# First version of a hand-synchronised DLRM tower: table lookups by one-hot matmul, three-part bf16 Gram matrices and an fp32 MLP

A Trainium2 kernel in raw Bass, reviewed for correctness before it was run.

## The reference

~~~python
import numpy as np
import jax
import jax.numpy as jnp
def _softmax(x, axis=-1):
    return jax.nn.softmax(x, axis=axis)
def _gelu(x):
    return jax.nn.gelu(x, approximate=True)
def _silu(x):
    return jax.nn.silu(x)
def _sigmoid(x):
    return jax.nn.sigmoid(x)
def _layernorm(x, axis=-1, eps=1e-05):
    m = jnp.mean(x, axis=axis, keepdims=True)
    v = jnp.var(x, axis=axis, keepdims=True)
    return (x - m) / jnp.sqrt(v + eps)
def _scatter_add(tgt, idx, src, axis=0):
    return tgt.at[idx].add(src)
def _segment_sum(src, seg, n):
    return jax.ops.segment_sum(src, seg, n)
kernel_name = 'mk_dlrm_tower_d1_rec_r8_f8b1e9'
def setup_inputs(seed: int=0):
    np.random.seed(seed)
    _w = jnp.asarray
    def _rec_inputs():
        import jax
        import jax.numpy as jnp
        _tk = jax.random.key(seed)
        dense_ctx = jax.random.normal(jax.random.fold_in(_tk, 190), (512, 16), jnp.float32)
        ids = jnp.stack([jax.random.randint(jax.random.fold_in(_tk, 200 + f), (512,), 0, v, jnp.int32) for f, v in enumerate([1250, 1000, 125000, 125000, 1250, 1000, 1250, 1000, 125000, 1000, 12500, 1250, 125000, 125000, 12500, 1000, 125000, 1000, 12500, 125000, 1000, 1250, 125000, 1250, 1250, 125000, 1000, 12500, 1250, 12500, 125000, 1000, 12500, 12500, 12500, 1000, 125000, 125000, 125000, 12500, 1250, 12500, 1250, 1250, 12500, 1250, 1250, 1250, 1000, 1000])], axis=1)
        tbl_0 = 0.05 * jax.random.normal(jax.random.fold_in(_tk, 500 + 0), (1250, 16), jnp.float32)
        tbl_1 = 0.05 * jax.random.normal(jax.random.fold_in(_tk, 500 + 1), (1000, 16), jnp.float32)
        tbl_2 = 0.05 * jax.random.normal(jax.random.fold_in(_tk, 500 + 2), (125000, 16), jnp.float32)
        tbl_3 = 0.05 * jax.random.normal(jax.random.fold_in(_tk, 500 + 3), (125000, 16), jnp.float32)
        tbl_4 = 0.05 * jax.random.normal(jax.random.fold_in(_tk, 500 + 4), (1250, 16), jnp.float32)
        tbl_5 = 0.05 * jax.random.normal(jax.random.fold_in(_tk, 500 + 5), (1000, 16), jnp.float32)
        tbl_6 = 0.05 * jax.random.normal(jax.random.fold_in(_tk, 500 + 6), (1250, 16), jnp.float32)
        tbl_7 = 0.05 * jax.random.normal(jax.random.fold_in(_tk, 500 + 7), (1000, 16), jnp.float32)
        tbl_8 = 0.05 * jax.random.normal(jax.random.fold_in(_tk, 500 + 8), (125000, 16), jnp.float32)
        tbl_9 = 0.05 * jax.random.normal(jax.random.fold_in(_tk, 500 + 9), (1000, 16), jnp.float32)
        tbl_10 = 0.05 * jax.random.normal(jax.random.fold_in(_tk, 500 + 10), (12500, 16), jnp.float32)
        tbl_11 = 0.05 * jax.random.normal(jax.random.fold_in(_tk, 500 + 11), (1250, 16), jnp.float32)
        tbl_12 = 0.05 * jax.random.normal(jax.random.fold_in(_tk, 500 + 12), (125000, 16), jnp.float32)
        tbl_13 = 0.05 * jax.random.normal(jax.random.fold_in(_tk, 500 + 13), (125000, 16), jnp.float32)
        tbl_14 = 0.05 * jax.random.normal(jax.random.fold_in(_tk, 500 + 14), (12500, 16), jnp.float32)
        tbl_15 = 0.05 * jax.random.normal(jax.random.fold_in(_tk, 500 + 15), (1000, 16), jnp.float32)
        tbl_16 = 0.05 * jax.random.normal(jax.random.fold_in(_tk, 500 + 16), (125000, 16), jnp.float32)
        tbl_17 = 0.05 * jax.random.normal(jax.random.fold_in(_tk, 500 + 17), (1000, 16), jnp.float32)
        tbl_18 = 0.05 * jax.random.normal(jax.random.fold_in(_tk, 500 + 18), (12500, 16), jnp.float32)
        tbl_19 = 0.05 * jax.random.normal(jax.random.fold_in(_tk, 500 + 19), (125000, 16), jnp.float32)
        tbl_20 = 0.05 * jax.random.normal(jax.random.fold_in(_tk, 500 + 20), (1000, 16), jnp.float32)
        tbl_21 = 0.05 * jax.random.normal(jax.random.fold_in(_tk, 500 + 21), (1250, 16), jnp.float32)
        tbl_22 = 0.05 * jax.random.normal(jax.random.fold_in(_tk, 500 + 22), (125000, 16), jnp.float32)
        tbl_23 = 0.05 * jax.random.normal(jax.random.fold_in(_tk, 500 + 23), (1250, 16), jnp.float32)
        tbl_24 = 0.05 * jax.random.normal(jax.random.fold_in(_tk, 500 + 24), (1250, 16), jnp.float32)
        tbl_25 = 0.05 * jax.random.normal(jax.random.fold_in(_tk, 500 + 25), (125000, 16), jnp.float32)
        tbl_26 = 0.05 * jax.random.normal(jax.random.fold_in(_tk, 500 + 26), (1000, 16), jnp.float32)
        tbl_27 = 0.05 * jax.random.normal(jax.random.fold_in(_tk, 500 + 27), (12500, 16), jnp.float32)
        tbl_28 = 0.05 * jax.random.normal(jax.random.fold_in(_tk, 500 + 28), (1250, 16), jnp.float32)
        tbl_29 = 0.05 * jax.random.normal(jax.random.fold_in(_tk, 500 + 29), (12500, 16), jnp.float32)
        tbl_30 = 0.05 * jax.random.normal(jax.random.fold_in(_tk, 500 + 30), (125000, 16), jnp.float32)
        tbl_31 = 0.05 * jax.random.normal(jax.random.fold_in(_tk, 500 + 31), (1000, 16), jnp.float32)
        tbl_32 = 0.05 * jax.random.normal(jax.random.fold_in(_tk, 500 + 32), (12500, 16), jnp.float32)
        tbl_33 = 0.05 * jax.random.normal(jax.random.fold_in(_tk, 500 + 33), (12500, 16), jnp.float32)
        tbl_34 = 0.05 * jax.random.normal(jax.random.fold_in(_tk, 500 + 34), (12500, 16), jnp.float32)
        tbl_35 = 0.05 * jax.random.normal(jax.random.fold_in(_tk, 500 + 35), (1000, 16), jnp.float32)
        tbl_36 = 0.05 * jax.random.normal(jax.random.fold_in(_tk, 500 + 36), (125000, 16), jnp.float32)
        tbl_37 = 0.05 * jax.random.normal(jax.random.fold_in(_tk, 500 + 37), (125000, 16), jnp.float32)
        tbl_38 = 0.05 * jax.random.normal(jax.random.fold_in(_tk, 500 + 38), (125000, 16), jnp.float32)
        tbl_39 = 0.05 * jax.random.normal(jax.random.fold_in(_tk, 500 + 39), (12500, 16), jnp.float32)
        tbl_40 = 0.05 * jax.random.normal(jax.random.fold_in(_tk, 500 + 40), (1250, 16), jnp.float32)
        tbl_41 = 0.05 * jax.random.normal(jax.random.fold_in(_tk, 500 + 41), (12500, 16), jnp.float32)
        tbl_42 = 0.05 * jax.random.normal(jax.random.fold_in(_tk, 500 + 42), (1250, 16), jnp.float32)
        tbl_43 = 0.05 * jax.random.normal(jax.random.fold_in(_tk, 500 + 43), (1250, 16), jnp.float32)
        tbl_44 = 0.05 * jax.random.normal(jax.random.fold_in(_tk, 500 + 44), (12500, 16), jnp.float32)
        tbl_45 = 0.05 * jax.random.normal(jax.random.fold_in(_tk, 500 + 45), (1250, 16), jnp.float32)
        tbl_46 = 0.05 * jax.random.normal(jax.random.fold_in(_tk, 500 + 46), (1250, 16), jnp.float32)
        tbl_47 = 0.05 * jax.random.normal(jax.random.fold_in(_tk, 500 + 47), (1250, 16), jnp.float32)
        tbl_48 = 0.05 * jax.random.normal(jax.random.fold_in(_tk, 500 + 48), (1000, 16), jnp.float32)
        tbl_49 = 0.05 * jax.random.normal(jax.random.fold_in(_tk, 500 + 49), (1000, 16), jnp.float32)
        _rk = jax.random.fold_in(_tk, 7)
        W_top1 = 0.0283866 * jax.random.normal(jax.random.fold_in(_tk, 801), (1241, 512), jnp.float32)
        W_top2 = 0.0441942 * jax.random.normal(jax.random.fold_in(_tk, 802), (512, 256), jnp.float32)
        W_top3 = 0.0625 * jax.random.normal(jax.random.fold_in(_tk, 803), (256, 1), jnp.float32)
        b_top1 = jnp.zeros((512,), jnp.float32)
        b_top2 = jnp.zeros((256,), jnp.float32)
        return (dense_ctx, ids, tbl_0, tbl_1, tbl_2, tbl_3, tbl_4, tbl_5, tbl_6, tbl_7, tbl_8, tbl_9, tbl_10, tbl_11, tbl_12, tbl_13, tbl_14, tbl_15, tbl_16, tbl_17, tbl_18, tbl_19, tbl_20, tbl_21, tbl_22, tbl_23, tbl_24, tbl_25, tbl_26, tbl_27, tbl_28, tbl_29, tbl_30, tbl_31, tbl_32, tbl_33, tbl_34, tbl_35, tbl_36, tbl_37, tbl_38, tbl_39, tbl_40, tbl_41, tbl_42, tbl_43, tbl_44, tbl_45, tbl_46, tbl_47, tbl_48, tbl_49, W_top1, b_top1, W_top2, b_top2, W_top3)
    dense_ctx, ids, tbl_0, tbl_1, tbl_2, tbl_3, tbl_4, tbl_5, tbl_6, tbl_7, tbl_8, tbl_9, tbl_10, tbl_11, tbl_12, tbl_13, tbl_14, tbl_15, tbl_16, tbl_17, tbl_18, tbl_19, tbl_20, tbl_21, tbl_22, tbl_23, tbl_24, tbl_25, tbl_26, tbl_27, tbl_28, tbl_29, tbl_30, tbl_31, tbl_32, tbl_33, tbl_34, tbl_35, tbl_36, tbl_37, tbl_38, tbl_39, tbl_40, tbl_41, tbl_42, tbl_43, tbl_44, tbl_45, tbl_46, tbl_47, tbl_48, tbl_49, W_top1, b_top1, W_top2, b_top2, W_top3 = _rec_inputs()
    def _L0_rec_setup():
        import jax, jax.numpy as jnp
        import numpy as np
        _NUM_FIELDS = 50
        _I_IDX, _J_IDX = np.triu_indices(_NUM_FIELDS, k=1)
        key = jax.random.key(seed)
        x = jax.random.normal(key, (2048, _NUM_FIELDS, 16), dtype=jnp.float32)
        return {'x': x}
    _L0_rec_all = _L0_rec_setup()
    _L0_rec_in = {k: v for k, v in _L0_rec_all.items() if k in ()}
    del _L0_rec_all
    return {'dense_ctx': dense_ctx, 'ids': ids, 'tbl_0': tbl_0, 'tbl_1': tbl_1, 'tbl_2': tbl_2, 'tbl_3': tbl_3, 'tbl_4': tbl_4, 'tbl_5': tbl_5, 'tbl_6': tbl_6, 'tbl_7': tbl_7, 'tbl_8': tbl_8, 'tbl_9': tbl_9, 'tbl_10': tbl_10, 'tbl_11': tbl_11, 'tbl_12': tbl_12, 'tbl_13': tbl_13, 'tbl_14': tbl_14, 'tbl_15': tbl_15, 'tbl_16': tbl_16, 'tbl_17': tbl_17, 'tbl_18': tbl_18, 'tbl_19': tbl_19, 'tbl_20': tbl_20, 'tbl_21': tbl_21, 'tbl_22': tbl_22, 'tbl_23': tbl_23, 'tbl_24': tbl_24, 'tbl_25': tbl_25, 'tbl_26': tbl_26, 'tbl_27': tbl_27, 'tbl_28': tbl_28, 'tbl_29': tbl_29, 'tbl_30': tbl_30, 'tbl_31': tbl_31, 'tbl_32': tbl_32, 'tbl_33': tbl_33, 'tbl_34': tbl_34, 'tbl_35': tbl_35, 'tbl_36': tbl_36, 'tbl_37': tbl_37, 'tbl_38': tbl_38, 'tbl_39': tbl_39, 'tbl_40': tbl_40, 'tbl_41': tbl_41, 'tbl_42': tbl_42, 'tbl_43': tbl_43, 'tbl_44': tbl_44, 'tbl_45': tbl_45, 'tbl_46': tbl_46, 'tbl_47': tbl_47, 'tbl_48': tbl_48, 'tbl_49': tbl_49, 'W_top1': W_top1, 'b_top1': b_top1, 'W_top2': W_top2, 'b_top2': b_top2, 'W_top3': W_top3}
def reference(dense_ctx, ids, tbl_0, tbl_1, tbl_2, tbl_3, tbl_4, tbl_5, tbl_6, tbl_7, tbl_8, tbl_9, tbl_10, tbl_11, tbl_12, tbl_13, tbl_14, tbl_15, tbl_16, tbl_17, tbl_18, tbl_19, tbl_20, tbl_21, tbl_22, tbl_23, tbl_24, tbl_25, tbl_26, tbl_27, tbl_28, tbl_29, tbl_30, tbl_31, tbl_32, tbl_33, tbl_34, tbl_35, tbl_36, tbl_37, tbl_38, tbl_39, tbl_40, tbl_41, tbl_42, tbl_43, tbl_44, tbl_45, tbl_46, tbl_47, tbl_48, tbl_49, W_top1, b_top1, W_top2, b_top2, W_top3):
    import jax
    import jax.numpy as jnp
    def _L0_rec_ref(x):
        import jax, jax.numpy as jnp
        import numpy as np
        _NUM_FIELDS = 50
        _I_IDX, _J_IDX = np.triu_indices(_NUM_FIELDS, k=1)
        gram = jnp.einsum('bid,bjd->bij', x, x)
        return gram[:, _I_IDX, _J_IDX]
    e = jnp.stack([tbl_0[ids[:, 0]], tbl_1[ids[:, 1]], tbl_2[ids[:, 2]], tbl_3[ids[:, 3]], tbl_4[ids[:, 4]], tbl_5[ids[:, 5]], tbl_6[ids[:, 6]], tbl_7[ids[:, 7]], tbl_8[ids[:, 8]], tbl_9[ids[:, 9]], tbl_10[ids[:, 10]], tbl_11[ids[:, 11]], tbl_12[ids[:, 12]], tbl_13[ids[:, 13]], tbl_14[ids[:, 14]], tbl_15[ids[:, 15]], tbl_16[ids[:, 16]], tbl_17[ids[:, 17]], tbl_18[ids[:, 18]], tbl_19[ids[:, 19]], tbl_20[ids[:, 20]], tbl_21[ids[:, 21]], tbl_22[ids[:, 22]], tbl_23[ids[:, 23]], tbl_24[ids[:, 24]], tbl_25[ids[:, 25]], tbl_26[ids[:, 26]], tbl_27[ids[:, 27]], tbl_28[ids[:, 28]], tbl_29[ids[:, 29]], tbl_30[ids[:, 30]], tbl_31[ids[:, 31]], tbl_32[ids[:, 32]], tbl_33[ids[:, 33]], tbl_34[ids[:, 34]], tbl_35[ids[:, 35]], tbl_36[ids[:, 36]], tbl_37[ids[:, 37]], tbl_38[ids[:, 38]], tbl_39[ids[:, 39]], tbl_40[ids[:, 40]], tbl_41[ids[:, 41]], tbl_42[ids[:, 42]], tbl_43[ids[:, 43]], tbl_44[ids[:, 44]], tbl_45[ids[:, 45]], tbl_46[ids[:, 46]], tbl_47[ids[:, 47]], tbl_48[ids[:, 48]], tbl_49[ids[:, 49]]], axis=1)
    z = _L0_rec_ref(e)
    z = z.reshape(z.shape[0], -1)
    h = jnp.concatenate([z, dense_ctx], axis=1)
    h = jnp.maximum(h @ W_top1 + b_top1, 0.0)
    h = jnp.maximum(h @ W_top2 + b_top2, 0.0)
    y = h @ W_top3
    return y
_drawn_inputs = setup_inputs
def setup_inputs(seed=0):
    import zlib
    import numpy as np
    out = dict(_drawn_inputs(seed))
    spreads = {'b_top1': (0.0, 0.1), 'b_top2': (0.0, 0.1)}
    factors = {'tbl_0': 5.13,
     'tbl_1': 5.061,
     'tbl_2': 4.221,
     'tbl_3': 4.486,
     'tbl_4': 4.085,
     'tbl_5': 4.774,
     'tbl_6': 4.427,
     'tbl_7': 4.308,
     'tbl_8': 4.889,
     'tbl_9': 4.574,
     'tbl_10': 4.596,
     'tbl_11': 4.637,
     'tbl_12': 4.364,
     'tbl_13': 4.296,
     'tbl_14': 4.35,
     'tbl_15': 4.396,
     'tbl_16': 5.224,
     'tbl_17': 4.528,
     'tbl_18': 4.871,
     'tbl_19': 4.985,
     'tbl_20': 4.469,
     'tbl_21': 4.611,
     'tbl_22': 4.906,
     'tbl_23': 4.81,
     'tbl_24': 4.66,
     'tbl_25': 4.732,
     'tbl_26': 4.729,
     'tbl_27': 5.081,
     'tbl_28': 4.82,
     'tbl_29': 4.872,
     'tbl_30': 4.892,
     'tbl_31': 5.635,
     'tbl_32': 4.716,
     'tbl_33': 5.016,
     'tbl_34': 5.505,
     'tbl_35': 4.528,
     'tbl_36': 4.685,
     'tbl_37': 4.58,
     'tbl_38': 4.507,
     'tbl_39': 4.288,
     'tbl_40': 4.394,
     'tbl_41': 4.72,
     'tbl_42': 4.435,
     'tbl_43': 4.634,
     'tbl_44': 4.763,
     'tbl_45': 4.579,
     'tbl_46': 4.737,
     'tbl_47': 4.239,
     'tbl_48': 4.576,
     'tbl_49': 4.592}
    for name, (base, spread) in spreads.items():
        noise = np.random.default_rng([zlib.crc32(name.encode()), seed]).standard_normal(out[name].shape)
        drawn = base * np.exp(spread * noise) if base else spread * noise
        out[name] = jnp.asarray(drawn.astype(out[name].dtype))
    for name, factor in factors.items():
        out[name] = (out[name] * factor).astype(out[name].dtype)
    return out
~~~

## The kernel

A first version; none has passed the check yet.

The kernel computes the whole recommendation tower on one core with explicit semaphores. The 26 small tables are held in SBUF, split into three bf16 parts and looked up by one-hot matmuls, while the 24 large tables are gathered by indirect DMA and turned on the tensor engine. Gram matrices per sample are formed from six part products, which restores near-fp32 accuracy. The upper triangle is then packed into 12 slots that match a host-permuted `W_top1`, and a three-layer fp32 MLP follows.

~~~python
import concourse.bass as bass
from concourse import mybir
from contextlib import ExitStack
BATCH = 512
FIELDS = 50
DIM = 16
P = 128
TILES = BATCH // P
HIDDEN1, HIDDEN2 = 512, 256
ROWS = [1250, 1000, 125000, 125000, 1250, 1000, 1250, 1000, 125000, 1000, 12500, 1250, 125000, 125000, 12500,
        1000, 125000, 1000, 12500, 125000, 1000, 1250, 125000, 1250, 1250, 125000, 1000, 12500, 1250, 12500,
        125000, 1000, 12500, 12500, 12500, 1000, 125000, 125000, 125000, 12500, 1250, 12500, 1250, 1250, 12500,
        1250, 1250, 1250, 1000, 1000]
HI = 125
SMALL = [f for f in range(FIELDS) if ROWS[f] == 1250] + [f for f in range(FIELDS) if ROWS[f] == 1000]
BIG = [f for f in range(FIELDS) if ROWS[f] > 1250]
ORDER = SMALL + BIG
NS, NB = len(SMALL), len(BIG)
PAIRS = NS // 2
LO = [ROWS[f] // HI for f in SMALL]
LO_AT = [sum(LO[:s]) for s in range(NS + 1)]
PARTS = 3
K3 = PARTS * DIM
LEFT = [0, 1, 2, 0, 0, 1]
RIGHT = [0, 1, 0, 2, 1, 0]
KG = DIM * len(LEFT)
G12 = 12
SLOTS = 12
RECT_AT = {1: 0, 2: 12, 3: 36}
TRI_AT = 72
LAST_AT = 116
DENSE_AT, DENSE_SLOT = 72, 11
FINAL_AT = 88
SLOT_ROWS = [128] * 8 + [116] * 3 + [FINAL_AT + 1]
SPF = 8
FILLS = P // SPF
OH_RING = 8
ID_RING = 3
SPLIT_CHUNKS = [(0, 2), (2, 5), (5, 9), (9, PAIRS)]
def dlrm_tower(nc, a, out):
    f32, bf16, fp16, i32 = mybir.dt.float32, mybir.dt.bfloat16, mybir.dt.float16, mybir.dt.int32
    ALU = mybir.AluOpType
    ACT = mybir.ActivationFunctionType
    ctx = ExitStack()
    with ctx:
        def sb(name, shape, dt):
            return ctx.enter_context(nc.sbuf_tensor(name, shape, dt))
        def pb(name, shape, dt):
            return ctx.enter_context(nc.psum_tensor(name, shape, dt))
        def sem(name):
            return ctx.enter_context(nc.semaphore(name))
        id_scratch = nc.dram_tensor("id_scratch", (NS, BATCH), fp16, kind="Internal").ap()
        ids = sb("ids", [P, TILES, FIELDS], i32)
        ids_h = sb("ids_h", [P, TILES, NS], fp16)
        id_rows = sb("id_rows", [NS, BATCH], fp16)
        id_all = sb("id_all", [HI, ID_RING, 2, BATCH], fp16)
        iota_i = sb("iota_i", [HI, 18], i32)
        iota_f = sb("iota_f", [HI, 18], f32)
        ident = sb("ident", [P, P], f32)
        ident_b = sb("ident_b", [P, P], bf16)
        ident_h = sb("ident_h", [P, P], fp16)
        gram_mem = sb("gram_mem", [P, FIELDS * P], f32)
        gram = gram_mem[0:FIELDS, :].rearrange("i (j b) -> i j b", b=P)
        tbl = gram_mem[0:HI, 0:LO_AT[NS] * DIM].rearrange("p (l d) -> p l d", d=DIM)
        w1 = sb("w1", [P, SLOTS, HIDDEN1], f32)
        tbl3 = w1[0:HI, :, :].rearrange("p s n -> p (s n)")[:, 0:LO_AT[NS] * K3 // 2].bitcast(bf16)
        tbl3 = tbl3.rearrange("p (l k) -> p l k", k=K3)
        onehot = sb("onehot", [HI, OH_RING, BATCH], bf16)
        emb = sb("emb", [P, 2, NB, DIM], f32)
        emb3 = sb("emb3", [P, 2, NB, K3], bf16)
        lhs = sb("lhs", [KG, TILES, FIELDS, P], bf16)
        rhs = sb("rhs", [KG, TILES, FIELDS, P], bf16)
        z = sb("z", [P, SLOTS, P], f32)
        dense = sb("dense", [P, TILES, DIM], f32)
        dense_t = sb("dense_t", [DIM, BATCH], f32)
        w2 = sb("w2", [P, HIDDEN1 // P, HIDDEN2], f32)
        vec = sb("vec", [8, P], f32)
        vec_t = sb("vec_t", [P, 8], f32)
        h1 = sb("h1", [P, HIDDEN1 // P, P], f32)
        h2 = sb("h2", [P, HIDDEN2 // P, P], f32)
        y = sb("y", [P, TILES], f32)
        ps_look = [pb(f"ps_look{i}", [P, BATCH], f32) for i in range(2)]
        ps_tr = [pb(f"ps_tr{i}", [P, 1024], bf16) for i in range(2)]
        ps_gram = [pb(f"ps_gram{i}", [P, SPF, 64], f32) for i in range(2)]
        ps_h1 = pb("ps_h1", [P, HIDDEN1 // P, P], f32)
        ps_h2 = pb("ps_h2", [P, 512], f32)
        ps_ids = ps_tr[0][0:NS, 0:BATCH].bitcast(fp16)
        ps_dense = ps_h1[0:DIM, :, :]
        ps_vec = ps_h2[:, 0:8]
        ids_in = sem("ids_in")
        tbl_in = [sem(f"tbl_in{c}") for c in range(len(SPLIT_CHUNKS))]
        w1_in, w2_in, vec_in, dense_in = sem("w1_in"), sem("w2_in"), sem("vec_in"), sem("dense_in")
        ident_zero, ident_ok, ident_b_ok = sem("ident_zero"), sem("ident_ok"), sem("ident_b_ok")
        ident_h_ok = sem("ident_h_ok")
        iota_ok, iota_f_ok = sem("iota_ok"), sem("iota_f_ok")
        ids_h_ok, ids_turned, id_rows_ok = sem("ids_h_ok"), sem("ids_turned"), sem("id_rows_ok")
        id_scratch_ok = sem("id_scratch_ok")
        id_all_in = [sem(f"id_all_in{i}") for i in range(ID_RING)]
        pair_compared = sem("pair_compared")
        high_ok, rest_ok, mid_ok, tbl3_ok = sem("high_ok"), sem("rest_ok"), sem("mid_ok"), sem("tbl3_ok")
        onehot_ok, onehot_used = sem("onehot_ok"), sem("onehot_used")
        looked_up, look_copied = sem("looked_up"), sem("look_copied")
        rows_in = [sem(f"rows_in{t}") for t in range(TILES)]
        e_high, e_rest, e_mid, emb3_ok = sem("e_high"), sem("e_rest"), sem("e_mid"), sem("emb3_ok")
        turned, turned_copied = sem("turned"), sem("turned_copied")
        small_ops = [sem(f"small_ops{i}") for i in range(2)]
        big_ops = [sem(f"big_ops{i}") for i in range(TILES)]
        gram_ok = sem("gram_ok")
        gram_out_act, gram_out_dve = sem("gram_out_act"), sem("gram_out_dve")
        z_in = sem("z_in")
        dense_turned, dense_t_ok, vec_turned, vec_t_ok = (sem("dense_turned"), sem("dense_t_ok"),
                                                          sem("vec_turned"), sem("vec_t_ok"))
        layer1, h1_ok, layer2, h2_ok = sem("layer1"), sem("h1_ok"), sem("layer2"), sem("h2_ok")
        layer3, y_ok, out_ok = sem("layer3"), sem("y_ok"), sem("out_ok")
        moves = [(RECT_AT[g], 12 * g, 0, 12, 0, 12 * g) for g in (1, 2, 3)]
        moves += [(TRI_AT + 11 * g, 11, 0, 11, 12 * g, 12 * g + 1) for g in range(4)]
        moves += [(LAST_AT, 12, 2 * q, 2, 12 * q, 48) for q in range(4)]
        moves += [(FINAL_AT, 1, DENSE_SLOT, 1, 48, 49)]
        Z_COUNT = 16 * (len(moves) + 1)
        copies = [(0, 48, 0, 16), (0, 64, 0, 32), (1, 0, 0, 32), (1, 32, 0, 16), (1, 48, 32, 16),
                  (1, 64, 16, 16), (1, 80, 0, 16)]
        OPS_COUNT = 16 * len(copies)
        block = ctx.enter_context(nc.Block())
        @block.sync
        def _(sp):
            sp.dma_start(ids[:, :, :], a["ids"].rearrange("(p t) f -> p t f", t=TILES)).then_inc(ids_in, 16)
            sp.dma_start(vec[0:4, :], a["b_top1"].rearrange("(c p) -> c p", p=P)).then_inc(vec_in, 16)
            sp.dma_start(vec[4:6, :], a["b_top2"].rearrange("(c p) -> c p", p=P)).then_inc(vec_in, 16)
            sp.dma_start(vec[6:8, :], a["W_top3"].rearrange("(c p) n -> c (p n)", p=P)).then_inc(vec_in, 16)
            sp.dma_start(dense[:, :, :], a["dense_ctx"].rearrange("(p t) d -> p t d", t=TILES)).then_inc(dense_in, 16)
            sp.wait_ge(id_rows_ok, 1)
            sp.dma_start(id_scratch, id_rows[:, :]).then_inc(id_scratch_ok, 16)
            sp.wait_ge(id_scratch_ok, 16)
            for q in range(PAIRS):
                if q >= ID_RING:
                    sp.wait_ge(pair_compared, q - ID_RING + 1)
                src = id_scratch[2 * q:2 * q + 2, :].rearrange("(o f) b -> o f b", o=1).broadcast_to((HI, 2, BATCH))
                sp.dma_start(id_all[:, q % ID_RING, :, :], src).then_inc(id_all_in[q % ID_RING], 16)
                if q == 4:
                    sp.dma_start(w2[:, :, :], a["W_top2"].rearrange("(c p) n -> p c n", p=P)).then_inc(w2_in, 16)
            def spread(tiles, fields, done):
                for side, row, src, rows in copies:
                    dst = (lhs, rhs)[side]
                    sp.dma_start(dst[row:row + rows, tiles, fields, :],
                                 lhs[src:src + rows, tiles, fields, :]).then_inc(done, 16)
            def spread_big(t):
                sp.wait_ge(turned_copied, 3 * (t + 1))
                spread(slice(t, t + 1), slice(NS, FIELDS), big_ops[t])
            def fill_z(t):
                if t >= 1:
                    sp.wait_ge(layer1, t)
                sp.dma_start(z[DENSE_AT:DENSE_AT + DIM, DENSE_SLOT, :], dense_t[:, t * P:(t + 1) * P]).then_inc(z_in, 16)
                sp.wait_ge(gram_out_act, FILLS // 2 * (t + 1))
                sp.wait_ge(gram_out_dve, FILLS // 2 * (t + 1))
                for row, rows, slot, slots, i, j in moves:
                    sp.dma_start(z[row:row + rows, slot:slot + slots, :], gram[i:i + rows, j:j + slots, :]).then_inc(z_in, 16)
            spread_big(0)
            sp.wait_ge(look_copied, NS)
            spread(slice(0, 1), slice(0, NS), small_ops[0])
            for s in range(0, SLOTS, 4):
                sp.dma_start(w1[:, s:s + 4, :], a["w1_slots"][:, s:s + 4, :]).then_inc(w1_in, 16)
            spread(slice(1, TILES), slice(0, NS), small_ops[1])
            sp.wait_ge(dense_t_ok, 1)
            spread_big(1)
            fill_z(0)
            for t in range(1, TILES):
                if t + 1 < TILES:
                    spread_big(t + 1)
                fill_z(t)
            sp.wait_ge(y_ok, TILES)
            sp.dma_start(out.rearrange("(p t) o -> p (t o)", t=TILES), y[:, :]).then_inc(out_ok, 16)
            sp.wait_ge(out_ok, 16)
        @block.gpsimd
        def _(pool):
            pool.memset(ident[:, :], 0.0).then_inc(ident_zero, 1)
            pool.iota(iota_i[:, 0:10], pattern=[[1, 10]], base=0, channel_multiplier=10)
            pool.iota(iota_i[:, 10:18], pattern=[[1, 8]], base=0, channel_multiplier=8).then_inc(iota_ok, 1)
            pool.wait_ge(ident_zero, 1)
            pool.affine_select(out=ident[:, :], in_=ident[:, :], compare_op=ALU.not_equal, fill=1.0, base=0,
                               pattern=[[-1, P]], channel_multiplier=1).then_inc(ident_ok, 1)
            pool.wait_ge(ids_in, 16)
            for t in range(TILES):
                if t >= 2:
                    pool.wait_ge(emb3_ok, t - 1)
                for k, f in enumerate(BIG):
                    pool.indirect_dma_start(
                        out=emb[:, t % 2, k, :], out_offset=None, in_=a[f"tbl_{f}"],
                        in_offset=bass.IndirectOffsetOnAxis(ap=ids[:, t, NS + k:NS + k + 1], axis=0),
                    ).then_inc(rows_in[t], 16)
        @block.scalar
        def _(act):
            for c, (q0, q1) in enumerate(SPLIT_CHUNKS):
                for s in range(2 * q0, 2 * q1):
                    act.dma_start(tbl[:, LO_AT[s]:LO_AT[s + 1], :],
                                  a[f"tbl_{SMALL[s]}"].rearrange("(p l) d -> p l d", l=LO[s])).then_inc(tbl_in[c], 16)
            for c, (q0, q1) in enumerate(SPLIT_CHUNKS):
                at = slice(LO_AT[2 * q0], LO_AT[2 * q1])
                act.wait_ge(tbl_in[c], 32 * (q1 - q0))
                act.activation(tbl3[:, at, 0:DIM], tbl[:, at, :], ACT.Copy).then_inc(high_ok, 1)
                act.wait_ge(rest_ok, c + 1)
                act.activation(tbl3[:, at, DIM:2 * DIM], tbl[:, at, :], ACT.Copy).then_inc(mid_ok, 1)
            def copy_looked(q):
                act.wait_ge(looked_up, q + 1)
                for e in range(2):
                    act.activation(lhs[0:K3, :, 2 * q + e, :],
                                   ps_look[q % 2][64 * e:64 * e + K3, :].rearrange("k (t p) -> k t p", p=P),
                                   ACT.Copy).then_inc(look_copied, 1)
            def copy_turned(t):
                for g in range(3):
                    n = 3 * t + g
                    act.wait_ge(turned, n + 1)
                    act.activation(lhs[0:K3, t, NS + 8 * g:NS + 8 * g + 8, :],
                                   ps_tr[n % 2][0:K3, :].rearrange("k (f b) -> k f b", f=8),
                                   ACT.Copy).then_inc(turned_copied, 1)
            def gram_out(t):
                if t >= 1:
                    act.wait_ge(z_in, Z_COUNT * t)
                for k in range(1, FILLS, 2):
                    act.wait_ge(gram_ok, FILLS * t + k + 1)
                    act.activation(gram[:, :, SPF * k:SPF * k + SPF],
                                   ps_gram[k % 2][0:FIELDS, :, 0:FIELDS].rearrange("i b j -> i j b"),
                                   ACT.Copy).then_inc(gram_out_act, 1)
            for q in range(PAIRS):
                copy_looked(q)
                if q == 8:
                    copy_turned(0)
            copy_turned(1)
            gram_out(0)
            for t in range(1, TILES):
                if t + 1 < TILES:
                    copy_turned(t + 1)
                gram_out(t)
        @block.vector
        def _(dve):
            dve.wait_ge(ident_ok, 1)
            dve.tensor_copy(ident_h[:, :], ident[:, :]).then_inc(ident_h_ok, 1)
            dve.wait_ge(ids_in, 16)
            dve.tensor_copy(ids_h[:, :, :], ids[:, :, 0:NS]).then_inc(ids_h_ok, 1)
            dve.tensor_copy(ident_b[:, :], ident[:, :]).then_inc(ident_b_ok, 1)
            dve.wait_ge(iota_ok, 1)
            dve.tensor_copy(iota_f[:, :], iota_i[:, :]).then_inc(iota_f_ok, 1)
            dve.wait_ge(ids_turned, 1)
            dve.tensor_copy(id_rows[:, :], ps_ids).then_inc(id_rows_ok, 1)
            dve.wait_ge(dense_turned, 1)
            dve.tensor_copy(dense_t[:, :].rearrange("d (t p) -> d t p", p=P), ps_dense).then_inc(dense_t_ok, 1)
            dve.wait_ge(vec_turned, 1)
            dve.tensor_copy(vec_t[:, :], ps_vec).then_inc(vec_t_ok, 1)
            def split_tables(c):
                q0, q1 = SPLIT_CHUNKS[c]
                at = slice(LO_AT[2 * q0], LO_AT[2 * q1])
                dve.wait_ge(high_ok, c + 1)
                dve.tensor_tensor(tbl[:, at, :], tbl[:, at, :], tbl3[:, at, 0:DIM], ALU.subtract).then_inc(rest_ok, 1)
                dve.wait_ge(mid_ok, c + 1)
                dve.tensor_tensor(tbl3[:, at, 2 * DIM:K3], tbl[:, at, :], tbl3[:, at, DIM:2 * DIM],
                                  ALU.subtract).then_inc(tbl3_ok, 1)
            def split_rows(t):
                e, e3 = emb[:, t % 2, :, :], emb3[:, t % 2, :, :]
                dve.wait_ge(rows_in[t], 16 * NB)
                if t >= 2:
                    dve.wait_ge(turned, 3 * (t - 1))
                dve.tensor_copy(e3[:, :, 0:DIM], e).then_inc(e_high, 1)
                dve.wait_ge(e_high, t + 1)
                dve.tensor_tensor(e, e, e3[:, :, 0:DIM], ALU.subtract).then_inc(e_rest, 1)
                dve.wait_ge(e_rest, t + 1)
                dve.tensor_copy(e3[:, :, DIM:2 * DIM], e).then_inc(e_mid, 1)
                dve.wait_ge(e_mid, t + 1)
                dve.tensor_tensor(e3[:, :, 2 * DIM:K3], e, e3[:, :, DIM:2 * DIM], ALU.subtract).then_inc(emb3_ok, 1)
            n = 0
            dve.wait_ge(iota_f_ok, 1)
            for q in range(PAIRS):
                for c, (q0, q1) in enumerate(SPLIT_CHUNKS):
                    if q == q0:
                        split_tables(c)
                dve.wait_ge(id_all_in[q % ID_RING], 16 * (q // ID_RING + 1))
                base = 0 if LO[2 * q] == 10 else 10
                for lo in range(LO[2 * q]):
                    for e in range(2):
                        if n >= OH_RING:
                            dve.wait_ge(onehot_used, n - OH_RING + 1)
                        last = dve.tensor_scalar(onehot[:, n % OH_RING, :], id_all[:, q % ID_RING, e, :],
                                                 iota_f[:, base + lo:base + lo + 1], None, ALU.is_equal)
                        last.then_inc(onehot_ok, 1)
                        n += 1
                dve.wait_ge(onehot_ok, n)
                dve.sem_inc(pair_compared, 1)
                if q == 7:
                    split_rows(0)
            split_rows(1)
            def gram_out(t):
                if t >= 1:
                    dve.wait_ge(z_in, Z_COUNT * t)
                for k in range(0, FILLS, 2):
                    dve.wait_ge(gram_ok, FILLS * t + k + 1)
                    dve.tensor_copy(gram[:, :, SPF * k:SPF * k + SPF],
                                    ps_gram[k % 2][0:FIELDS, :, 0:FIELDS].rearrange("i b j -> i j b")
                                    ).then_inc(gram_out_dve, 1)
            def relu1(t):
                dve.wait_ge(layer1, t + 1)
                if t >= 1:
                    dve.wait_ge(layer2, t)
                for c in range(HIDDEN1 // P):
                    dve.tensor_scalar(h1[:, c, :], ps_h1[:, c, :], vec_t[:, c:c + 1], 0.0, ALU.add, ALU.max
                                      ).then_inc(h1_ok, 1)
            def relu2(t):
                dve.wait_ge(layer2, t + 1)
                if t >= 1:
                    dve.wait_ge(layer3, t)
                for c in range(HIDDEN2 // P):
                    dve.tensor_scalar(h2[:, c, :], ps_h2[:, c * P:(c + 1) * P], vec_t[:, 4 + c:5 + c], 0.0,
                                      ALU.add, ALU.max).then_inc(h2_ok, 1)
                dve.wait_ge(layer3, t + 1)
                dve.tensor_copy(y[:, t:t + 1], ps_h2[:, 2 * P:2 * P + 1]).then_inc(y_ok, 1)
            gram_out(0)
            gram_out(1)
            split_rows(2)
            relu1(0)
            for t in range(2, TILES):
                gram_out(t)
                if t + 1 < TILES:
                    split_rows(t + 1)
                relu2(t - 2)
                relu1(t - 1)
            relu2(TILES - 2)
            relu1(TILES - 1)
            relu2(TILES - 1)
        @block.tensor
        def _(pe):
            pe.wait_ge(ident_h_ok, 1)
            pe.wait_ge(ids_h_ok, 1)
            for t in range(TILES):
                last = pe.transpose(ps_ids[:, t * P:(t + 1) * P], ids_h[:, t, :], ident_h[:, :])
            last.then_inc(ids_turned, 1)
            pe.wait_ge(dense_in, 16)
            for t in range(TILES):
                last = pe.transpose(ps_dense[:, t, :], dense[:, t, :], ident[:, :])
            last.then_inc(dense_turned, 1)
            pe.wait_ge(vec_in, 48)
            pe.transpose(ps_vec, vec[:, :], ident[0:8, 0:8]).then_inc(vec_turned, 1)
            pe.wait_ge(ident_b_ok, 1)
            pe.wait_ge(id_rows_ok, 1)
            def turn(t):
                pe.wait_ge(emb3_ok, t + 1)
                for g in range(3):
                    n = 3 * t + g
                    if n >= 2:
                        pe.wait_ge(turned_copied, n - 1)
                    for k in range(8):
                        last = pe.transpose(ps_tr[n % 2][0:K3, k * P:(k + 1) * P], emb3[:, t % 2, 8 * g + k, :],
                                            ident_b[:, :])
                    last.then_inc(turned, 1)
            n = 0
            for q in range(PAIRS):
                for c, (q0, q1) in enumerate(SPLIT_CHUNKS):
                    if q == q0:
                        pe.wait_ge(tbl3_ok, c + 1)
                if q >= 2:
                    pe.wait_ge(look_copied, 2 * (q - 1))
                lo_n = LO[2 * q]
                for lo in range(lo_n):
                    for e in range(2):
                        pe.wait_ge(onehot_ok, n + 1)
                        last = pe.matmul(ps_look[q % 2][64 * e:64 * e + K3, :],
                                         lhsT=tbl3[:, LO_AT[2 * q + e] + lo, :], rhs=onehot[:, n % OH_RING, :],
                                         start=lo == 0, stop=lo == lo_n - 1)
                        last.then_inc(onehot_used, 1)
                        n += 1
                pe.wait_ge(onehot_used, n)
                pe.sem_inc(looked_up, 1)
                if q == 8:
                    turn(0)
            turn(1)
            def gram_tile(t):
                pe.wait_ge(small_ops[min(t, 1)], OPS_COUNT)
                pe.wait_ge(big_ops[t], OPS_COUNT)
                for k in range(FILLS):
                    m = FILLS * t + k
                    if m >= 2:
                        pe.wait_ge((gram_out_dve, gram_out_act)[k % 2], (m - 2) // 2 + 1)
                    for s in range(SPF):
                        b = SPF * k + s
                        last = pe.matmul(ps_gram[k % 2][0:FIELDS, s, 0:FIELDS], lhsT=lhs[:, t, :, b],
                                         rhs=rhs[:, t, :, b], start=True, stop=True)
                    last.then_inc(gram_ok, 1)
            def first(t):
                pe.wait_ge(z_in, Z_COUNT * (t + 1))
                pe.wait_ge(w1_in, 48)
                if t == 0:
                    pe.wait_ge(dense_t_ok, 1)
                else:
                    pe.wait_ge(h1_ok, 4 * t)
                for c in range(HIDDEN1 // P):
                    for s in range(SLOTS):
                        r = SLOT_ROWS[s]
                        last = pe.matmul(ps_h1[:, c, :], lhsT=w1[0:r, s, c * P:(c + 1) * P], rhs=z[0:r, s, :],
                                         start=s == 0, stop=s == SLOTS - 1)
                last.then_inc(layer1, 1)
            def second(t):
                pe.wait_ge(h1_ok, 4 * (t + 1))
                pe.wait_ge(w2_in, 16)
                if t == 0:
                    pe.wait_ge(vec_t_ok, 1)
                else:
                    pe.wait_ge(y_ok, t)
                for c in range(HIDDEN2 // P):
                    for k in range(HIDDEN1 // P):
                        last = pe.matmul(ps_h2[:, c * P:(c + 1) * P], lhsT=w2[:, k, c * P:(c + 1) * P],
                                         rhs=h1[:, k, :], start=k == 0, stop=k == HIDDEN1 // P - 1)
                last.then_inc(layer2, 1)
                pe.wait_ge(h2_ok, 2 * (t + 1))
                for c in range(HIDDEN2 // P):
                    last = pe.matmul(ps_h2[:, 2 * P:2 * P + 1], lhsT=h2[:, c, :], rhs=vec_t[:, 6 + c:7 + c],
                                     start=c == 0, stop=c == HIDDEN2 // P - 1)
                last.then_inc(layer3, 1)
            gram_tile(0)
            gram_tile(1)
            turn(2)
            first(0)
            for t in range(2, TILES):
                gram_tile(t)
                if t + 1 < TILES:
                    turn(t + 1)
                second(t - 2)
                first(t - 1)
            second(TILES - 2)
            first(TILES - 1)
            second(TILES - 1)
def slot_rows():
    def pair(i, j):
        x, y = sorted((ORDER[i], ORDER[j]))
        return x * FIELDS - x * (x + 1) // 2 + y - x - 1
    where = []
    for j in range(FIELDS):
        for i in range(j):
            g = j // G12
            if j >= 48:
                at = (DENSE_SLOT, FINAL_AT) if i == 48 else (2 * (i // 12) + j - 48, LAST_AT + i % 12)
            elif i < G12 * g:
                at = (j - G12 * g, RECT_AT[g] + i)
            else:
                at = (j - G12 * g - 1, TRI_AT + 11 * g + i - G12 * g)
            where.append((*at, pair(i, j)))
    where += [(DENSE_SLOT, DENSE_AT + d, FIELDS * (FIELDS - 1) // 2 + d) for d in range(DIM)]
    return where
_INS = ["dense_ctx", "ids"] + [f"tbl_{f}" for f in range(FIELDS)] + ["w1_slots", "b_top1", "W_top2", "b_top2", "W_top3"]
def kernel(**inputs):
    import numpy as _np
    import concourse.bacc as _bacc
    from concourse import mybir as _mybir
    from concourse.bass_utils import run_bass_kernel_spmd as _run
    given = {name: _np.asarray(x) for name, x in inputs.items()}
    given["ids"] = given["ids"][:, ORDER]
    w1 = given["W_top1"]
    slots = _np.zeros((P, SLOTS, HIDDEN1), w1.dtype)
    where = _np.array(slot_rows())
    slots[where[:, 1], where[:, 0]] = w1[where[:, 2]]
    given["w1_slots"] = slots
    nc = _bacc.Bacc("TRN2", target_bir_lowering=False, num_devices=1)
    arrays, aps = {}, {}
    for name in _INS:
        x = _np.ascontiguousarray(given[name])
        arrays[f"in_{name}"] = x
        aps[name] = nc.dram_tensor(f"in_{name}", x.shape, _mybir.dt.from_np(x.dtype), kind="ExternalInput").ap()
    out = nc.dram_tensor("out_0", (BATCH, 1), _mybir.dt.float32, kind="ExternalOutput").ap()
    dlrm_tower(nc, aps, out)
    r = _run(nc, [arrays], core_ids=[0])
    return r.results[0]["out_0"]
~~~

## The check

The check is the build for the chip, then a run in the instruction-level simulator with its race detector on. The run must end, and the outputs must be finite and agree with the reference within bounds. The ways it can end:

A. it passes
B. a data race: two accesses to the same memory (SBUF, PSUM or DRAM) that nothing orders, a PSUM bank conflict among them
C. a semaphore race: a wait that different increments can meet, or an increment or clear that is not ordered with a wait and can change what the wait sees
D. deadlock or hang: instructions wait on each other for ever, whether the build finds the cycle, the simulator stops, or the run times out
E. NaN or inf turns up in an output or on the way
F. wrong values: finite, but they differ from the reference by more than the check allows
G. a read of memory that was never written or still holds another tile's data, or an access out of bounds
H. the build refuses the kernel: no space, an operand or instruction that the hardware rules do not allow, or a check of the builder such as low-precision accumulation
I. the chip stops the program with an error

## The review, before the run

**Least trusted place: the cycle between table splitting, one-hot lookup and the ACT copies.**

Three in-order queues share this phase.

- ACT runs its whole split loop over `SPLIT_CHUNKS` (four chunks) before any `copy_looked(q)`. Each trip contains `act.wait_ge(rest_ok, c + 1)`.
- DVE raises `rest_ok` in `split_tables(c)`, called lazily inside the pair loop under `if q == q0`. That is at q = 0, 2, 5 and 9.
- PE has two lookup banks, so `if q >= 2: pe.wait_ge(look_copied, 2 * (q - 1))`. Only ACT's `copy_looked` raises `look_copied`.

Traced with numbers:

1. Chunk 0 is split at q = 0. Pairs 0 and 1 have `LO` 10, so they make 20 one-hots each. PE consumes all 40 without needing `look_copied`, and `onehot_used` reaches 40.
2. DVE reaches q = 2 and splits chunk 1. ACT's trip c = 1 finishes. ACT then issues the high copy of chunk 2 and waits for `rest_ok >= 3`.
3. PE at q = 2 passes `tbl3_ok >= 2` and waits for `look_copied >= 2`. ACT has not reached `copy_looked(0)`, so the count is 0.
4. DVE writes one-hots 40 to 47 into the ring of 8. At n = 48 it waits for `onehot_used >= 41`, but the count stays at 40.
5. The third `rest_ok` comes from `split_tables(2)` at q = 5, after one-hot 99.

ACT waits on DVE, DVE on PE, and PE on ACT. No other instruction increments these three semaphores, so the cycle does not depend on timing. SP is held as well, because `spread_big(0)` needs `turned_copied` from ACT. Interleaving ACT's later split trips with `copy_looked`, or running all DVE splits before the pair loop, would remove the cycle.

**Checked and found safe**

- `id_all` ring: SP waits for `pair_compared >= q - 2` before reusing a slot. Each slot has its own DMA semaphore with the right multiple of 16.
- `onehot` ring: `onehot_used >= n - 7` guards each rewrite.
- `tbl`/`tbl3` split: `high_ok`, `rest_ok` and `mid_ok` order every read and in-place write across ACT and DVE.
- `w1` over `tbl3`: the loads follow `look_copied >= 26`, which follows every lookup matmul.
- `emb`: tiles 2 and 3 wait for `emb3_ok` 1 and 2. `rows_in[t]` collects 24 × 16.
- `lhs`/`rhs`: the seven `copies` reproduce `LEFT` and `RIGHT`, and 7 × 16 = 112 matches `OPS_COUNT`.
- `z`: 12 moves plus the dense copy give 13 × 16 = 208. Every row below `SLOT_ROWS` is written, and `slot_rows()` agrees with `moves`.
- PSUM: eight tensors of one bank each. The interleaved lookup groups use partitions 0–47 and 64–111, so their zero regions are separate quadrants by the Trainium skill (PSUM — Partial Sum Buffer).
- `ps_ids` shares `ps_tr[0]`, and PE waits for `id_rows_ok` before `turn`. The dense and vec aliases are released by `dense_t_ok` and `vec_t_ok`.
- SBUF: about 190 KiB per partition, below the roughly 208 KiB usable.
- Numerics: ids up to 1249 are exact in fp16. The six part products drop only terms near fp32 rounding.
- Transposes keep the input dtype. Iota values 10p + l and 8p + l match the table layout.

**Smaller doubts**

- The first `iota` has no increment of its own and relies on the second completing after it on the same queue.
- Some access patterns, such as the permuted PSUM reads in `gram_out` and the broadcast DRAM source, could meet a builder rule. Nothing in the code shown breaks one.

Chances: A 2%, B 2%, C 1%, D 91%, E 0.5%, F 0.5%, G 0.5%, H 2%, I 0.5%.

Forecast: D

## The result

The version deadlocked.

~~~text
DeadlockException: Deadlock detected!
simulate(): machine quiescent with 29 timeline(s) still parked — deadlock:
  core 0 I-1461: parked on SemWait { wait: SyncWait { sync_type: semaphore, id: 130, ant_name: Some("look_copied"), wait_mode: sem_ge_imm, wait_value: Some(2), wait_reg: None }, receive_overhead_ns: 12 }
  core 0 I-357: parked on SemWait { wait: SyncWait { sync_type: semaphore, id: 138, ant_name: Some("emb3_ok"), wait_mode: sem_ge_imm, wait_value: Some(1), wait_reg: None }, receive_overhead_ns: 8 }
  core 0 I-540: parked on SemWait { wait: SyncWait { sync_type: semaphore, id: 124, ant_name: Some("rest_ok"), wait_mode: sem_ge_imm, wait_value: Some(3), wait_reg: None }, receive_overhead_ns: 8 }
  core 0 I-542: parked on DeviceAcquire { device: Engine { engine: Activation, component: WAIT_STAGE }, role: OTHER, parts: DeviceParts { mask: 65535, mode: 0 } }
  core 0 I-544: parked on DeviceAcquire { device: Engine { engine: Activation, component: WAIT_STAGE }, role: OTHER, parts: DeviceParts { mask: 65535, mode: 0 } }
  core 0 I-546: parked on DeviceAcquire { device: Engine { engine: Activation, component: WAIT_STAGE }, role: OTHER, parts: DeviceParts { mask: 65535, mode: 0 } }
  core 0 I-547: parked on DeviceAcquire { device: Engine { engine: Activation, component: WAIT_STAGE }, role: OTHER, parts: DeviceParts { mask: 65535, mode: 0 } }
  core 0 I-549: parked on DeviceAcquire { device: Engine { engine: Activation, component: WAIT_STAGE }, role: OTHER, parts: DeviceParts { mask: 65535, mode: 0 } }
  core 0 I-550: parked on DeviceAcquire { device: Engine { engine: Activation, component: WAIT_STAGE }, role: OTHER, parts: DeviceParts { mask: 65535, mode: 0 } }
  core 0 I-552: parked on DeviceAcquire { device: Engine { engine: Activation, component: WAIT_STAGE }, role: OTHER, parts: DeviceParts { mask: 65535, mode: 0 } }
  core 0 I-553: parked on DeviceAcquire { device: Engine { engine: Activation, component: WAIT_STAGE }, role: OTHER, parts: DeviceParts { mask: 65535, mode: 0 } }
  core 0 I-559: parked on DeviceAcquire { device: Engine { engine: Activation, component: ISSUE_QUEUE }, role: OTHER, parts: DeviceParts { mask: 65535, mode: 0 } }
  core 0 I-69: parked on SemWait { wait: SyncWait { sync_type: semaphore, id: 122, ant_name: Some("pair_compared"), wait_mode: sem_ge_imm, wait_value: Some(3), wait_reg: None }, receive_overhead_ns: 0 }
  core 0 I-795: parked on SemWait { wait: SyncWait { sync_type: semaphore, id: 128, ant_name: Some("onehot_used"), wait_mode: s
~~~

## The repair

A later version passed the same check. Against the failing version:

~~~diff
--- before.py
+++ after.py
@@ -163,9 +163,9 @@
             sp.wait_ge(dense_t_ok, 1)
             spread_big(1)
             fill_z(0)
-            for t in range(1, TILES):
-                if t + 1 < TILES:
-                    spread_big(t + 1)
+            fill_z(1)
+            for t in range(2, TILES):
+                spread_big(t)
                 fill_z(t)
             sp.wait_ge(y_ok, TILES)
             sp.dma_start(out.rearrange("(p t) o -> p (t o)", t=TILES), y[:, :]).then_inc(out_ok, 16)
@@ -193,7 +193,8 @@
                 for s in range(2 * q0, 2 * q1):
                     act.dma_start(tbl[:, LO_AT[s]:LO_AT[s + 1], :],
                                   a[f"tbl_{SMALL[s]}"].rearrange("(p l) d -> p l d", l=LO[s])).then_inc(tbl_in[c], 16)
-            for c, (q0, q1) in enumerate(SPLIT_CHUNKS):
+            def split_tables(c):
+                q0, q1 = SPLIT_CHUNKS[c]
                 at = slice(LO_AT[2 * q0], LO_AT[2 * q1])
                 act.wait_ge(tbl_in[c], 32 * (q1 - q0))
                 act.activation(tbl3[:, at, 0:DIM], tbl[:, at, :], ACT.Copy).then_inc(high_ok, 1)
@@ -220,15 +221,19 @@
                     act.activation(gram[:, :, SPF * k:SPF * k + SPF],
                                    ps_gram[k % 2][0:FIELDS, :, 0:FIELDS].rearrange("i b j -> i j b"),
                                    ACT.Copy).then_inc(gram_out_act, 1)
+            split_tables(0)
             for q in range(PAIRS):
+                for c in range(1, len(SPLIT_CHUNKS)):
+                    if q == SPLIT_CHUNKS[c][0] - 2:
+                        split_tables(c)
                 copy_looked(q)
                 if q == 8:
                     copy_turned(0)
             copy_turned(1)
             gram_out(0)
-            for t in range(1, TILES):
-                if t + 1 < TILES:
-                    copy_turned(t + 1)
+            gram_out(1)
+            for t in range(2, TILES):
+                copy_turned(t)
                 gram_out(t)
         @block.vector
         def _(dve):
@@ -267,9 +272,10 @@
                 dve.tensor_tensor(e3[:, :, 2 * DIM:K3], e, e3[:, :, DIM:2 * DIM], ALU.subtract).then_inc(emb3_ok, 1)
             n = 0
             dve.wait_ge(iota_f_ok, 1)
+            split_tables(0)
             for q in range(PAIRS):
-                for c, (q0, q1) in enumerate(SPLIT_CHUNKS):
-                    if q == q0:
+                for c in range(1, len(SPLIT_CHUNKS)):
+                    if q == SPLIT_CHUNKS[c][0] - 1:
                         split_tables(c)
                 dve.wait_ge(id_all_in[q % ID_RING], 16 * (q // ID_RING + 1))
                 base = 0 if LO[2 * q] == 10 else 10
@@ -312,17 +318,18 @@
                 dve.tensor_copy(y[:, t:t + 1], ps_h2[:, 2 * P:2 * P + 1]).then_inc(y_ok, 1)
             gram_out(0)
             gram_out(1)
+            relu1(0)
+            relu2(0)
             split_rows(2)
-            relu1(0)
-            for t in range(2, TILES):
-                gram_out(t)
-                if t + 1 < TILES:
-                    split_rows(t + 1)
-                relu2(t - 2)
-                relu1(t - 1)
-            relu2(TILES - 2)
-            relu1(TILES - 1)
-            relu2(TILES - 1)
+            relu1(1)
+            gram_out(2)
+            relu2(1)
+            relu1(2)
+            split_rows(3)
+            gram_out(3)
+            relu2(2)
+            relu1(3)
+            relu2(3)
         @block.tensor
         def _(pe):
             pe.wait_ge(ident_h_ok, 1)
@@ -413,17 +420,18 @@
                 last.then_inc(layer3, 1)
             gram_tile(0)
             gram_tile(1)
+            first(0)
+            second(0)
             turn(2)
-            first(0)
-            for t in range(2, TILES):
-                gram_tile(t)
-                if t + 1 < TILES:
-                    turn(t + 1)
-                second(t - 2)
-                first(t - 1)
-            second(TILES - 2)
-            first(TILES - 1)
-            second(TILES - 1)
+            first(1)
+            gram_tile(2)
+            second(1)
+            first(2)
+            turn(3)
+            gram_tile(3)
+            second(2)
+            first(3)
+            second(3)
 def slot_rows():
     def pair(i, j):
         x, y = sorted((ORDER[i], ORDER[j]))
~~~

## Which parts matter

Each of these was run through the same check:

- the repair without its part at lines 270 to 272 (from `for q in range(PAIRS):`) of the failing version: passed the check
- the repair without its part at lines 315 to 426 (from `split_rows(2)`) of the failing version: passed the check
- only the part of the repair at lines 166 to 168 (from `for t in range(1, TILES):`) of the failing version: deadlocked, as before
- only the part of the repair at lines 196 to 196 (from `for c, (q0, q1) in enumerate(SPLIT_CHUNKS):`) of the failing version: deadlocked, as before
- only the part of the repair at lines 229 to 231 (from `for t in range(1, TILES):`) of the failing version: deadlocked, as before
- only the part of the repair at lines 270 to 272 (from `for q in range(PAIRS):`) of the failing version: deadlocked, as before

## Why

The fault is the order of work in three in-order queues.

- **ACT**: the loop `for c, (q0, q1) in enumerate(SPLIT_CHUNKS):` runs all four split trips, each with `act.wait_ge(rest_ok, c + 1)`, before the first `copy_looked(q)`.
- **DVE**: `split_tables(c)` raises `rest_ok`, and it runs only `if q == q0`, at q = 0, 2, 5 and 9.
- **PE**: from q = 2 it waits with `pe.wait_ge(look_copied, 2 * (q - 1))`, and only `copy_looked` raises that semaphore.

Order of events:

1. Pairs 0 and 1 have `LO` 10, so they make 40 one-hots. PE consumes all 40 with its two banks.
2. DVE splits chunk 1 at q = 2. ACT goes on to c = 2 and waits for `rest_ok` 3, which is I-540.
3. PE at q = 2 waits for `look_copied` 2, which is I-1461. ACT's copies stand after the split loop in its code, so the count is 0.
4. DVE fills the ring with one-hots 40 to 47. At n = 48 it needs `onehot_used` 41. I-795 is parked on that semaphore; the message is cut before the value. The third `rest_ok` is raised at q = 5, later in DVE's code.

The other named waits follow. SP needs `pair_compared` 3 for q = 5, and only two pairs are finished. The gpsimd queue needs `emb3_ok` 1 for t = 2, and `split_rows(0)` comes after q = 7.

For chunks 1 to 3, ACT's part of the repair calls `split_tables(c)` two pairs before the chunk starts. Two is the number of lookup banks. Before the chunk at q = 5, ACT has copied pairs 0 to 2. PE can then finish pair 4, and DVE reaches its split. This is a cure, because the waits can now be met.

The failing text holds a second cycle that the first hid. In ACT's tail, `copy_turned(2)` waits for `turned` 7 and precedes `gram_out(1)`. On PE, `turn(2)` comes after `gram_tile(1)`. That tile's k = 3 has m = 19 and needs `gram_out_act` 9, while `gram_out(0)` gives 8. The same pattern recurs for `copy_turned(3)`. The repair's ACT tail, with `gram_out(1)` before the loop and `copy_turned(t)` inside it, removes this.

The runs show that two parts are not needed when each is left out alone: DVE's earlier splits (lines 270 to 272) and the reordered DVE and PE tails (lines 315 to 426). The first of these alone still deadlocks, since chunk 2 would be split at q = 4, again after pair 2's one-hots. The ACT tail alone and the SP part alone also deadlock, because neither touches the first cycle. The run with only line 196 says little: it turns the loop into a function that nothing in that text calls, so `high_ok` never rises.

No run leaves out ACT's interleaving, ACT's tail or the SP part. By reading, the SP order matters only with the new PE tail, where `first(2)` precedes `turn(3)` while the old SP puts `spread_big(3)` before `fill_z(2)`. By reading, ACT's two changes alone remove both cycles (not run). The second cycle also rests on reading, not on a run.

## On a chip

It would hang there too: the waits are in the kernel's own engine streams, and the increments that would meet them stand behind those same waits. The Trainium skill (Debugging Trainium Hangs) names unsatisfiable semaphore waits as a cause of kernel hangs; no chip run is shown.

## The review in hindsight

The review was right, and the step that decided it was the third: PE at q = 2 needs `look_copied` 2 while ACT has not left its split loop. The values it counted match the printed waits on `look_copied` and `rest_ok`.

It explains SP's hold by `spread_big(0)`, while the message shows a wait on `pair_compared` 3, which SP meets earlier in its code. Its larger flaw is that it stopped at the first cycle and gave no account of the order of the tails, where `copy_turned(2)` precedes `gram_out(1)` on ACT but `turn(2)` follows `gram_tile(1)` on PE. Comparing `gram_out_act` 9 at m = 19 with the 8 increments of `gram_out(0)` would have shown it.

Its advice, "Interleaving ACT's later split trips with `copy_looked`, or running all DVE splits before the pair loop, would remove the cycle", is true of that cycle. By this trace the kernel would still have hung at the next one (not run).

## What to carry to other kernels

When several in-order engines share a pipeline, write each engine's sequence side by side. For every wait, find whether the increment stands on its engine behind something that needs the waiter. Count how far each producer can run ahead on its buffers (here two PSUM banks and a ring of eight one-hots), and check whether the work that the consumer waits for lies within that reach. After finding one cycle, trace the remaining phases as well, because the first deadlock can hide a later one.
